# A change to a kernel

A Trainium2 kernel in Tile for eight cores. Each change is traced through the code before it is run; then its result is given, and at the end why.

## The inputs

From the reference program:

~~~python
kernel_name = 'mk_seq_preln_d1_jaxref_r8_38cda3'
_drawn_inputs = setup_float32
def setup_float32(seed: int=0):
    np.random.seed(seed)
    _w = jnp.asarray
    def _L0_attn_setup():
        import jax, jax.numpy as jnp
        import numpy as np
        HEADS, D_MODEL, D_V = (16, 128, 64)
        D_K = D_MODEL // HEADS
        key = jax.random.key(0)
        k1, k2, k3, k4, k5 = jax.random.split(key, 5)
        B, T = (2, 256)
        s = 1.0 / np.sqrt(D_MODEL)
        return {'x': jax.random.normal(k1, (B, T, D_MODEL), dtype=jnp.float32), 'Wq': jax.random.normal(k2, (D_MODEL, HEADS * D_K), dtype=jnp.float32) * s, 'Wk': jax.random.normal(k3, (D_MODEL, HEADS * D_K), dtype=jnp.float32) * s, 'Wv': jax.random.normal(k4, (D_MODEL, HEADS * D_V), dtype=jnp.float32) * s, 'Wo': jax.random.normal(k5, (HEADS * D_V, D_MODEL), dtype=jnp.float32) * (1.0 / np.sqrt(HEADS * D_V))}
    _L0_attn_in = _L0_attn_setup()
    def _L0_ffn_setup():
        import jax, jax.numpy as jnp
        import numpy as np
        NUM_EXPERTS = 8
        EXPERT_CAPACITY = 2.0
        key = jax.random.key(0)
        k1, k2, k3, k4 = jax.random.split(key, 4)
        B, T, C, H, E = (4, 512, 128, 512, NUM_EXPERTS)
        x = jax.random.normal(k1, (B, T, C), jnp.float32)
        gate_w = jax.random.normal(k2, (C, E), jnp.float32) * 0.02
        w1 = jax.random.normal(k3, (E, C, H), jnp.float32) * 0.02
        w2 = jax.random.normal(k4, (E, H, C), jnp.float32) * 0.02
        return {'x': x, 'gate_w': gate_w, 'w1': w1, 'w2': w2}
    _L0_ffn_in = _L0_ffn_setup()
    _d = {'L0_attn_x': _L0_attn_in['x'], 'L0_attn_Wq': _L0_attn_in['Wq'], 'L0_attn_Wk': _L0_attn_in['Wk'], 'L0_attn_Wv': _L0_attn_in['Wv'], 'L0_attn_Wo': _L0_attn_in['Wo'], 'L0_ffn_gate_w': _L0_ffn_in['gate_w'], 'L0_ffn_w1': _L0_ffn_in['w1'], 'L0_ffn_w2': _L0_ffn_in['w2']}
    _x0 = _d['L0_attn_x']
    _d['L0_attn_x'] = jax.random.normal(jax.random.fold_in(jax.random.key(0), 1), (16, 256, 128), dtype=_x0.dtype)
    del _x0
    return _d
def setup_float32(seed=0):
    import zlib
    import numpy as np
    out = dict(_drawn_inputs(seed))
    spreads = {}
    factors = {'L0_ffn_gate_w': 5.358, 'L0_ffn_w1': 4.79, 'L0_ffn_w2': 4.711}
    for name, (base, spread) in spreads.items():
        noise = np.random.default_rng([zlib.crc32(name.encode()), seed]).standard_normal(out[name].shape)
        drawn = base * np.exp(spread * noise) if base else spread * noise
        out[name] = jnp.asarray(drawn.astype(out[name].dtype))
    for name, factor in factors.items():
        out[name] = (out[name] * factor).astype(out[name].dtype)
    return out
def setup_inputs():
    return {k: jnp.asarray(v).astype(jnp.bfloat16) for k, v in setup_float32(0).items()}
~~~

## The kernel

This version passes the check below.

~~~python
import numpy as np
import ml_dtypes
import concourse.bass as bass
from concourse import mybir
F32 = mybir.dt.float32
BF = mybir.dt.bfloat16
I32 = mybir.dt.int32
ALU = mybir.AluOpType
ACT = mybir.ActivationFunctionType
AX = mybir.AxisListType
PSUM = bass.MemoryType.PSUM
D = 128
H = 16
DV = 64
E = 8
HID = 512
CAP = 64
NV = (2, 2, 2, 2)
NVS = sorted(set(NV))
KB = {2: ((0, 1), (2, 3)), 3: ((0, 1), (2,), (3,)), 4: ((0, 1), (2, 3)), 1: ((0,), (1,), (2, 3))}
KT = (0, 0)
ON_POOL = ("mk01", "mk03", "mk10", "mk13", )
ON_ACT = ("ct1", "ct2", "ct4", "ct5", "ct6", "x21", "ye01", "ye11", )
ON_DVE = ("kk1", "nk0", "nk1", "vE10", "vE20", "vE30", "vE31", "xT0", "xi01", "xi10", )
ORDER = (
    "xr0 xr1 xr3 xr2 vE01 vm11 kq0 vE11 lt1 mk00 mk01 gm0 vE00 S0 mk03 S1 lc1 e0 vm10 mk02 vm30 vE10 e1 S2 sel0 vE30 km1 e2 S3 sel1 kk1 vm20 kq1 "
    "ctx0 vE20 sel2 e3 S4 mk11 mk10 vm21 rc0 mk12 e4 S5 na0 sel3 dmyy gm1 vE21 mk13 S6 nb0 e5 vm31 sel4 gp ctx1 vE31 e6 S7 sel5 rc1 gd na1 e7 S8 "
    "sel6 gw gf nb1 tr0 e8 ctx2 sel7 ct0 S9 rc2 wo0 sel8 nb2 e9 tr1 na2 S10 ct1 ctx3 sel9 e10 tr2 rc3 wo1 na3 S11 ct2 sel10 nb3 S12 e11 wo2 IF "
    "ctx4 sel11 e12 tr3 rc4 S13 ct3 S14 sel12 e13 nb4 wo3 na4 x20 e14 S15 sel13 ctx5 bn0 T0 e15 sel14 rc5 tr4 xT0 xc0 ct4 nb5 gate0 na5 lv0 sel15 "
    "rs0 ctx6 mx0 xn0 sb0 tr5 rc6 wo4 ex0 nb6 ct5 rz1 sm0 na6 wo5 rr0 p0 ctx7 key0 tr6 nk0 rc7 kb000 ct6 nb7 na7 kb001 cV0010 wo6 cA0002 cV0001 "
    "tr7 kb011 cV0000 cA0003 ct7 cA0013 wt4 cV0011 wt5 cA0112 wo7 wt6 cA0103 wt7 kb010 cA0102 bn1 xT1 dmcx x21 cV0110 gate1 xc1 lv1 cV0100 cA0012 "
    "dmcx cV0101 rs1 cA0113 dmcx mx1 xn1 oh00 dmcx sb1 gat00 sp00 cV0111 ex1 xi00 oh01 tbl h001 sm1 rr1 sp01 gat01 p1 h000 key1 xi01 str00 nk1 "
    "kb100 sev00 ge000 kb101 ge001 cV1001 y000 cV1010 cA1002 kb110 cV1000 cA1012 cV1011 y001 cA1013 cV1101 h011 cA1003 cV1111 str01 ge011 ye00 "
    "h010 oh10 kb111 ge010 sev01 gat10 sp10 cV1100 cA1102 y010 xi10 cA1112 cb00 cV1110 cA1103 y011 h100 cA1113 str10 ye01 h101 oh11 ge100 cb01 "
    "sev10 ge101 sp11 gat11 oa0 y100 xi11 y101 h110 ye10 h111 ge110 str11 cb10 ge111 sev11 y110 y111 dmcx ye11 cb11 oa1 "
).split()
def input_shard_spec():
    return {"L0_attn_x": (("core_a", "core_b", "hbm"), None, None)}
def _consts(nc):
    i = np.arange(128)
    ident = np.eye(128, dtype=np.float32)
    slot = np.arange(CAP)
    sg = 2 * slot - 255
    iota = [np.stack([slot if w < nv else sg for w in range(4)], axis=1).reshape(-1) for nv in NVS] + [slot, sg]
    iota = np.broadcast_to(np.concatenate(iota), (128, (len(NVS) * 4 + 2) * CAP)).astype(np.float32)
    mean = np.full((128, 128), 1.0 / 128, np.float32)
    sel = np.zeros((128, E, 128), np.float32)
    for r in range(24):
        sel[r, r % 8, :] = 1.0
    cb = np.concatenate([ident, mean, iota, sel.reshape(128, -1)], axis=1).astype(ml_dtypes.bfloat16)
    qm = np.stack([((i // 8) % 4 == j) for j in range(4)], axis=1).astype(np.float32)
    eps = np.full((128, 1), 1e-5, np.float32)
    tie = np.stack([255 - 2 * i, 254 - 2 * i], axis=1).astype(np.int32)
    tie = np.repeat(tie[:, :, None], E, axis=2).reshape(128, 16).view(np.float32)
    hsum = ((i[:, None] // 8) == np.arange(H)[None, :]).astype(np.float32)
    cf = np.concatenate([qm, eps, tie, hsum, ident], axis=1).astype(np.float32)
    return nc.inline_tensor(np.ascontiguousarray(cb), name="cb"), nc.inline_tensor(np.ascontiguousarray(cf), name="cf")
def kernel(tc, ins, outs):
    nc = tc.nc
    x = ins["L0_attn_x"]
    out = outs[0]
    cb_d, cf_d = _consts(nc)
    V, A, G, T, S_ = nc.vector, nc.scalar, nc.gpsimd, nc.tensor, nc.sync
    with (
        tc.tile_pool(name="w", bufs=1) as wp,
        tc.tile_pool(name="pt", bufs=6) as ptp,
        tc.tile_pool(name="s", bufs=2) as sp,
        tc.tile_pool(name="ct", bufs=5) as ctp,
        tc.tile_pool(name="htp", bufs=5) as htp,
        tc.tile_pool(name="sl", bufs=1) as slp,
        tc.tile_pool(name="cx", bufs=2, space=PSUM) as pcx,
        tc.tile_pool(name="yy", bufs=1, space=PSUM) as py,
        tc.tile_pool(name="ms", bufs=1, space=PSUM) as pms,
    ):
        sc_cm = tc.tile_pool(name="sc", bufs=2, space=PSUM, reuse_waits="tile")
        psc = sc_cm.__enter__()
        class Early:
            def __init__(self, pool):
                self.pool, self.next = pool, None
            def early(self, name):
                if self.next is None:
                    self.next = self.pool.tile([128, 512], F32, name=name)
                return self.next
            def tile(self, shape, dt, name):
                t, self.next = self.next, None
                if t is None:
                    return self.pool.tile(shape, dt, name=name)
                return t[:] if dt == F32 else t[:].bitcast(dt)
        xlo = wp.tile([128, 2, D], BF, name="xlo")
        G.memset(xlo[:], 0.0)
        pcx, py, pms = Early(pcx), Early(py), Early(pms)
        def bank(pool, shape, dt, name):
            t = pool.tile([128, 2048 // (2 if dt == BF else 4)], dt, name=name)
            n = int(np.prod(shape[1:]))
            v = t[0 : shape[0], 0:n]
            if len(shape) == 3:
                v = v.rearrange("p (a b) -> p a b", b=shape[2])
            elif len(shape) == 4:
                v = v.rearrange("p (a b c) -> p a b c", b=shape[2], c=shape[3])
            return v
        A.preload_act_table_set("natural_log_exp_and_others")
        x_sb = wp.tile([128, 4, D], BF, name="x_sb")
        xp = wp.tile([128, 4, D], BF, name="xp")
        cb = wp.tile([128, 256 + (len(NVS) * 4 + 2) * CAP + E * 128], BF, name="cb")
        cf = wp.tile([128, 37], F32, name="cf")
        wq = wp.tile([128, 128], BF, name="wq")
        wk = wp.tile([128, 128], BF, name="wk")
        wv = wp.tile([128, H * DV], BF, name="wv")
        wo = wp.tile([128, 4, 2, D], BF, name="wo")
        gw = wp.tile([128, E], BF, name="gw")
        w1 = wp.tile([128, E, HID], BF, name="w1")
        w2 = wp.tile([128, E, 4, D], BF, name="w2")
        xr = x.rearrange("b (k p) c -> p (b k) c", p=128)
        S_.dma_start(out=x_sb[:, 0:2, :], in_=xr[:, 0:2, :])
        A.dma_start(out=cf[:], in_=cf_d[:, 0:37])
        G.dma_start(out=cb[:, 0:128], in_=cb_d[:, 0:128])
        S_.dma_start(out=wq[:], in_=ins["L0_attn_Wq"][:, :])
        S_.dma_start(out=wk[:], in_=ins["L0_attn_Wk"][:, :])
        S_.dma_start(out=x_sb[:, 2:4, :], in_=xr[:, 2:4, :])
        S_.dma_start(out=wv[:], in_=ins["L0_attn_Wv"][:, :])
        S_.dma_start(out=xp[:].rearrange("p (b k) c -> p b (k c)", b=2), in_=x.rearrange("b (p k) c -> p b (k c)", p=128))
        wod = ins["L0_attn_Wo"].rearrange("(pr f j d) c -> f d j pr c", pr=2, f=2, j=4, d=64)
        for f in range(2):
            for pr in range(2):
                S_.dma_start(out=wo[64 * f : 64 * f + 64, :, pr, :], in_=wod[f, :, :, pr, :])
        S_.dma_start(out=gw[:], in_=ins["L0_ffn_gate_w"][:, :])
        S_.dma_start(out=cb[:, 128:], in_=cb_d[:, 128:])
        S_.dma_start(out=w1[:], in_=ins["L0_ffn_w1"].rearrange("e c h -> c e h"))
        S_.dma_start(out=w2[:], in_=ins["L0_ffn_w2"].rearrange("e (k p) c -> p e k c", p=128))
        ident = cb[:, 0:128]
        mean = cb[:, 128:256]
        iota = {nv: cb[:, 256 + 256 * k : 512 + 256 * k].rearrange("p (s e) -> p s e", e=4) for k, nv in enumerate(NVS)}
        slots = cb[:, 256 + 256 * len(NVS) : 256 + 256 * len(NVS) + 2 * CAP].rearrange("p (u s) -> p u s", u=2)
        sel = cb[0:24, 256 + 256 * len(NVS) + 2 * CAP :].rearrange("p (e m) -> p e m", m=128)
        qmask = cf[:, 0:4]
        eps = cf[:, 4:5]
        hsum = cf[:, 21:37]
        tie = cf[:, 5:21].rearrange("p (a e) -> p a e", e=E)
        identf_t = wp.tile([128, 128], F32, name="identf")
        S_.dma_start(out=identf_t[:], in_=cf_d[:, 37:165])
        identf = identf_t[:]
        def stats(src, tag):
            st = sp.tile([128, 2, 6], F32, name="st" + tag)
            mv = sp.tile([128, 2, 2], F32, name="mv" + tag)
            lv = sp.tile([128, 2], F32, name="lv" + tag)
            rs = sp.tile([128, 2], F32, name="rs" + tag)
            for i in range(2):
                V.bn_stats(out=st[:, i, :], in_=src(i))
            for i in range(2):
                V.bn_aggr(out=mv[:, i, :], in_=st[:, i, :])
            A.activation(lv[:], mv[:, :, 1], ACT.Ln, bias=eps)
            A.activation(rs[:], lv[:], ACT.Exp, scale=-0.5)
            return mv, rs
        def apply(dst, src, mv, rs):
            for i in range(2):
                V.tensor_scalar(
                    out=dst[:, i, :], in0=src(i), scalar1=mv[:, i, 0:1], scalar2=rs[:, i : i + 1],
                    op0=ALU.subtract, op1=ALU.mult,
                )
        zz = wp.tile([128, 512], BF, name="zz")
        V.memset(zz[:], 0.0)
        dum = wp.tile([128, 1], F32, name="dum")
        neg = wp.tile([128, 1], F32, name="neg")
        V.memset(neg[:], -1.0)
        kq = wp.tile([128, 2, 2, 256], BF, name="kq")
        xres = wp.tile([128, 4, D], F32, name="xres")
        qm = wp.tile([128, 4, 512], BF, name="qm")
        v = wp.tile([128, 4, H, DV + 1], BF, name="v")
        x2 = wp.tile([128, 4, D], F32, name="x2")
        G.memset(v[:, :, :, DV : DV + 1], 1.0)
        xnT = [None, None]
        def warm(n):
            dm = psc.tile([128, 2, 512], F32, name="sc")[:, 0, :]
            for _ in range(n):
                T.matmul(dm, lhsT=zz[:, 0:128], rhs=zz[:], start=True, stop=True)
        xnb = [None, None]
        lnst = [None, None]
        def ln_stats(b):
            lnst[b] = stats(lambda i: x_sb[:, 2 * b + i, :], "1")
        def ln_apply(b):
            xnb[b] = sp.tile([128, 2, D], BF, name="xn")
            apply(xnb[b], lambda i: x_sb[:, 2 * b + i, :], *lnst[b])
        def ln_transpose(b, pool, name):
            tp = bank(pool, [128, 2, 128], BF, name)
            for i in range(2):
                T.transpose(tp[:, i, :], xnb[b][:, i, :], ident)
            xnT[b] = sp.tile([128, 2, 128], BF, name="xt")
            V.tensor_copy(xnT[b][:], tp)
        def qk_mm(b, which, pool, name):
            p = bank(pool, [128, 256], F32, name)
            T.matmul(p, lhsT=(wq if which == "q" else wk)[:], rhs=xnT[b][:].rearrange("p a b -> p (a b)"), start=True, stop=True)
            return p
        def q_mask(b, j, src, eng=None):
            ts = slice(256 * b, 256 * b + 256)
            if eng is G:
                G.tensor_tensor(out=qm[:, j, ts], in0=src, in1=qmask[:, j : j + 1].to_broadcast([128, 256]), op=ALU.mult)
                return
            V.tensor_scalar(out=qm[:, j, ts], in0=src, scalar1=qmask[:, j : j + 1], scalar2=None, op0=ALU.mult)
        def v_mm(i, hh, pool, name):
            vps = bank(pool, [128, 8, 64], F32, name)
            T.matmul(vps.rearrange("p h d -> p (h d)"), lhsT=xnT[i // 2][:, i % 2, :], rhs=wv[:, hh * 512 : (hh + 1) * 512], start=True, stop=True)
            return vps
        def v_ev(i, hh, vps, eng):
            dst = v[:, i, 8 * hh : 8 * hh + 8, 0:DV]
            if eng is A:
                A.copy(dst, vps)
            else:
                V.tensor_copy(dst, vps)
        def scores(b, j, half):
            sc = psc.tile([128, 2, 512], F32, name="sc")
            t0 = b * 256
            for u in range(2):
                g = half * 2 + u
                rows = slice(32 * g, 32 * g + 32)
                T.matmul(sc[:, u, 128:384], lhsT=kq[rows, b, 0, 0:128], rhs=qm[rows, j, t0 : t0 + 256], start=True, stop=True)
                T.matmul(sc[:, u, 0:128], lhsT=kq[rows, b, 0, 128:256], rhs=qm[rows, j, t0 + 128 : t0 + 256], start=True, stop=True)
            return sc
        def probs(sc):
            pt = ptp.tile([128, 2, 384], BF, name="pt")
            A.activation(pt[:], sc[:, :, 0:384], ACT.Exp, scale=8.0 ** -0.5)
            dg = pt[:, :, 0:256].rearrange("p a (k q) -> p a k q", q=128)
            G.affine_select(
                out=dg, in_=dg, pattern=[[0, 2], [0, 2], [1, 128]], compare_op=ALU.is_ge, fill=0.0, base=0, channel_multiplier=-1,
            )
            return pt
        def ctx_mm(b, j, pts, pool=None, nm="cx", guard=None):
            cxs = []
            for q in range(2):
                raw = (pool or pcx).tile([128, 512], F32, name=nm)
                cx = raw[:, 0 : 4 * (DV + 1)].rearrange("p (a b) -> p a b", b=DV + 1)
                if guard is not None and q == 0:
                    T.matmul(raw[0:1, 320 : 320 + H], lhsT=guard[:], rhs=hsum, start=True, stop=True)
                    T.matmul(raw[:, 344 : 344 + E], lhsT=mean, rhs=gw[:], start=True, stop=True)
                    cxs.append((raw[0:1, 320 : 320 + H], raw[:, 344 : 344 + E]))
                for g in range(4):
                    h = 4 * g + j
                    pt, u = pts[g // 2], g % 2
                    if q == 0:
                        T.matmul(cx[:, g, :], lhsT=pt[:, u, 128:256], rhs=v[:, 2 * b, h, :], start=True, stop=True)
                    else:
                        T.matmul(cx[:, g, :], lhsT=pt[:, u, 256:384], rhs=v[:, 2 * b, h, :], start=True, stop=False)
                        T.matmul(cx[:, g, :], lhsT=pt[:, u, 0:128], rhs=v[:, 2 * b + 1, h, :], start=False, stop=True)
                cxs.append(cx)
            return cxs
        def norm(cxs):
            cn = sp.tile([128, 2, 4, DV], BF, name="cn")
            rd = sp.tile([128, 2, 4], F32, name="rd")
            for q in range(2):
                V.reciprocal(rd[:, q], cxs[q][:, :, DV])
            for q in range(2):
                V.tensor_tensor(out=cn[:, q], in0=cxs[q][:, :, 0:DV], in1=rd[:, q].unsqueeze(2).to_broadcast([128, 4, DV]), op=ALU.mult)
            return cn
        def ctx_tr(cn):
            tp = bank(pms, [128, 2, 256], BF, "ms")
            for q in range(2):
                for pr in range(2):
                    T.transpose(tp[:, pr, 128 * q : 128 * q + 128], cn[:, q, 2 * pr : 2 * pr + 2, :].rearrange("p a d -> p (a d)"), ident)
            return tp
        def ct_ev(tp, eng=None):
            ct = ctp.tile([128, 2, 256], BF, name="ct")
            (A.copy if eng is A else V.tensor_copy)(ct[:], tp)
            return ct
        def wo_mm(y, j, ct):
            for q in range(2):
                for pr in range(2):
                    T.matmul(
                        y[:, q, :], lhsT=ct[:, pr, q : q + 255 : 2], rhs=wo[:, j, pr, :],
                        start=(j == 0 and pr == 0 and q == 0), stop=(j == 3 and pr == 1), skip_group_check=True,
                    )
        o_sb = [wp.tile([128, 2 * D], BF, name=f"o_sb{b}") for b in range(2)]
        def onehot(st, qd, nv):
            V.tensor_tensor(
                out=st["S"][:, qd],
                in0=iota[nv].unsqueeze(1).to_broadcast([128, 2, CAP, 4]),
                in1=st["vb", qd][:].unsqueeze(2).to_broadcast([128, 2, CAP, 4]), op=ALU.is_equal,
            )
        def p_onehot(st, qd, nv):
            st["Sp", qd] = sp.tile([128, 2, 4, CAP], BF, name="Sp")
            G.tensor_tensor(
                out=st["Sp", qd][:], in0=st["S"][:, qd].rearrange("p i s e -> p i e s"),
                in1=st["p"][:, :, 4 * qd : 4 * qd + 4].unsqueeze(3).to_broadcast([128, 2, 4, CAP]), op=ALU.mult,
            )
        def gather(st, qd, pool, nm):
            xb = pool.tile([128, 512], F32, name=nm)
            for i in range(2):
                T.matmul(xb[:, 0:256], lhsT=st["xn2"][:, i, :], rhs=st["S"][:, qd, i].rearrange("p s e -> p (s e)"), start=(i == 0), stop=(i == 1))
            st["xb", qd] = xb
        def evac(eng, dst, src):
            (A.copy if eng is A else V.tensor_copy)(dst, src)
        def xin_ev(st, qd, eng):
            xb = st["xb", qd]
            evac(eng, st["xin"][:, 4 * qd : 4 * qd + 4, :], xb[:, 0:256].rearrange("p (s e) -> p e s", e=4))
        def s_tr(st, qd, pool, nm):
            tp = bank(pool, [128, 2, 256], BF, nm)
            for c in range(2):
                for i in range(2):
                    T.transpose(tp[:, c, 128 * i : 128 * i + 128], st["Sp", qd][:, i, 2 * c : 2 * c + 2, :].rearrange("p e s -> p (e s)"), ident)
            st["tp", qd] = tp
        def s_ev(st, qd, eng):
            evac(eng, st["spt"][:, 2 * qd : 2 * qd + 2, :], st["tp", qd])
        def h_mm(st, qd, half, dst):
            for w in range(2):
                e = 4 * qd + 2 * half + w
                for hc in range(4):
                    T.matmul(dst[:, w, hc, :], lhsT=w1[:, e, hc * 128 : (hc + 1) * 128], rhs=st["xin"][:, e, :], start=True, stop=True)
        def y_mm(st, qd, half, ht, yp):
            for k in range(4):
                for u in range(2):
                    e = 4 * qd + 2 * half + u
                    T.matmul(yp[64 * u : 64 * u + 64, half, :], lhsT=ht[:, u, k, :], rhs=w2[:, e, k, :], start=(k == 0), stop=(k == 3))
        def y_ev(st, qd, yp, eng):
            evac(eng, st["ys"][:, 2 * qd : 2 * qd + 2, :], yp)
        def combine(st, qd, op):
            for c in (2 * qd, 2 * qd + 1):
                for i in range(2):
                    T.matmul(op[:, i, :], lhsT=st["spt"][:, c, 128 * i : 128 * i + 128], rhs=st["ys"][:, c, :], start=(c == 0 and i == 0), stop=(c == 3), skip_group_check=True)
        def o_add(b, op, eng=None):
            (eng or V).tensor_tensor(out=o_sb[b][:], in0=op.rearrange("p a c -> p (a c)"), in1=x2[:, 2 * b : 2 * b + 2, :].rearrange("p a c -> p (a c)"), op=ALU.add)
        SAFE = 60.0
        safe_bits = int(np.float32(SAFE * 8.0 ** 0.5).view(np.int32))
        absm = wp.tile([128, 2, 2], F32, name="absm")
        def guard_max(b):
            V.tensor_reduce(out=absm[:, b, :], in_=kq[:, b], axis=AX.X, op=ALU.max, apply_absolute_value=True)
        def guard_prod():
            mx = wp.tile([128, 2], F32, name="gmx")
            V.tensor_tensor(out=mx[:], in0=absm[:, 0, :], in1=absm[:, 1, :], op=ALU.max)
            pr = wp.tile([128, 1], F32, name="gpr")
            V.tensor_tensor(out=pr[:], in0=mx[:, 0:1], in1=mx[:, 1:2], op=ALU.mult)
            return pr
        def slow_attention():
            sl = lambda shape, dt, name: slp.tile(shape, dt, name=name)
            cm = sl([128, 2, 256], F32, "scm")
            G.memset(cm[:], 0.0)
            for qb in range(2):
                G.affine_select(out=cm[:, qb, :], in_=cm[:, qb, :], pattern=[[-1, 256]], compare_op=ALU.is_ge, fill=-3e38, base=qb, channel_multiplier=2)
            wos = sl([64, H, D], BF, "swos")
            S_.dma_start(out=wos[:], in_=ins["L0_attn_Wo"].rearrange("(h d) c -> d h c", d=DV))
            with tc.For_i(0, 2, 1) as b, tc.For_i(0, 2, 1) as qb, tc.For_i(0, H, 1) as h:
                qh = sl([128, 128], BF, "sqh")
                kk = sl([128, 256], BF, "skk")
                vh = sl([128, 2, DV], BF, "svh")
                wh = sl([64, D], BF, "swh")
                V.tensor_tensor(out=qh[:], in0=kq[:].rearrange("p b w (t k) -> p b w k t", k=2)[:, bass.ds(b, 1), 1, bass.ds(qb, 1), :].rearrange("p a o t -> p (a o t)"), in1=hsum[:, bass.ds(h, 1)].to_broadcast([128, 128]), op=ALU.mult)
                V.tensor_copy(kk[:], kq[:, bass.ds(b, 1), 0, :].rearrange("p a t -> p (a t)"))
                V.tensor_copy(vh[:], v[:, bass.ds(2 * b, 2), bass.ds(h, 1), 0:DV].rearrange("p a o d -> p a (o d)"))
                V.tensor_copy(wh[:], wos[:, bass.ds(h, 1), :].rearrange("p a c -> p (a c)"))
                sps = bank(pcx, [128, 256], F32, "cx")
                T.matmul(sps, lhsT=qh[:], rhs=kk[:], start=True, stop=True)
                ss = sl([128, 256], F32, "ss")
                V.scalar_tensor_tensor(out=ss[:], in0=sps, scalar=8.0 ** -0.5, in1=cm[:, bass.ds(qb, 1), :].rearrange("p a t -> p (a t)"), op0=ALU.mult, op1=ALU.add)
                nm = sl([128, 1], F32, "snm")
                V.tensor_reduce(out=nm[:], in_=ss[:], axis=AX.X, op=ALU.max, negate=True)
                den = sl([128, 1], F32, "sden")
                A.activation(ss[:], ss[:], ACT.Exp, bias=nm[:], accum_out=den[:])
                rd = sl([128, 1], F32, "srd")
                V.reciprocal(rd[:], den[:])
                pn = sl([128, 256], BF, "spn")
                V.tensor_scalar(out=pn[:], in0=ss[:], scalar1=rd[:], scalar2=None, op0=ALU.mult)
                tp = bank(pms, [128, 2, 128], BF, "ms")
                for k in range(2):
                    T.transpose(tp[:, k, :], pn[:, 128 * k : 128 * k + 128], ident)
                pT = sl([128, 2, 128], BF, "spT")
                V.tensor_copy(pT[:], tp)
                cps = bank(pcx, [DV, 128], F32, "cx")
                for k in range(2):
                    T.matmul(cps, lhsT=vh[:, k, :], rhs=pT[:, k, :], start=(k == 0), stop=(k == 1))
                cT = sl([DV, 128], BF, "scT")
                V.tensor_copy(cT[:], cps)
                yps = bank(pms, [128, D], F32, "ms")
                T.matmul(yps, lhsT=cT[:], rhs=wh[:], start=True, stop=True)
                xo = xres[:, bass.ds(2 * b + qb, 1), :].rearrange("p a c -> p (a c)")
                V.tensor_tensor(out=xo, in0=yps, in1=xo, op=ALU.add)
        def run(g, n=99):
            for _ in range(n):
                if next(g, 1) == 1:
                    return
        ALLE = {mybir.EngineType.PE, mybir.EngineType.Activation, mybir.EngineType.DVE, mybir.EngineType.Pool}
        states = [{}, {}]
        gwc = wp.tile([128, E], F32, name="gwc")
        with tc.manual_schedule(engines=ALLE), nc.allow_low_precision(reason="integer counts of at most 256 are exact in bf16"):
            warm(10)
            ln_stats(0)
            ln_apply(0)
            ln_stats(1)
            ln_transpose(0, pms, "ms")
            ln_apply(1)
            warm(1)
            kp = qk_mm(0, "k", pcx, "cx")
            qp = qk_mm(0, "q", pcx, "cx")
            v00 = v_mm(0, 0, py, "yy")
            v01 = v_mm(0, 1, pms, "ms")
            A.copy(kq[:, 0, 0, :], kp)
            F = {}
            C = {}
            pk_box = []
            pt, cts = {}, {}
            xnT[1] = sp.tile([128, 2, 128], BF, name="xt")
            seq = [(b, j, h) for b in range(2) for j in range(4) for h in range(2)]
            x2v = lambda b: x2[:, 2 * b : 2 * b + 2, :]
            FILL = 0
            for i, h, t in ((0, 0, v00), (0, 1, v01)):
                C["v", i, h] = t
            def f_kq0():
                V.tensor_copy(kq[:, 0, 1, :], qp)
            def f_mk(b, j):
                e = G if f"mk{b}{j}" in ON_POOL else V
                if e is G:
                    q_mask(b, j, kq[:, b, 1, :], G)
                else:
                    q_mask(b, j, kq[:, b, 1, :])
            def f_vm(i, h):
                pool, nm = {(1, 1): (pcx, "cx"), (1, 0): (py, "yy")}.get((i, h), (pms, "ms"))
                C["v", i, h] = v_mm(i, h, pool, nm)
            def f_vE(i, h):
                v_ev(i, h, C["v", i, h], V if f"vE{i}{h}" in ON_DVE else A)
            def f_lt1():
                C["lt"] = bank(pms, [128, 2, 128], BF, "ms")
                for i in range(2):
                    T.transpose(C["lt"][:, i, :], xnb[1][:, i, :], ident)
            def f_lc1():
                (A.copy if "lc1" in ON_ACT else V.tensor_copy)(xnT[1][:], C["lt"])
            def f_km1():
                C["km"] = bank(py, [128, 2, 256], F32, "yy")
                for i, w in enumerate((wk, wq)):
                    T.matmul(C["km"][:, i, :], lhsT=w[:], rhs=xnT[1][:].rearrange("p a b -> p (a b)"), start=True, stop=True)
            def f_kc1(which, nm):
                (V.tensor_copy if nm in ON_DVE else A.copy)(kq[:, 1, which, :], C["km"][:, which, :])
            def f_gd():
                raw = pms.tile([128, 1024], BF, name="ms")[:, 0:128].bitcast(F32)
                T.matmul(raw[0:1, 0:H], lhsT=C["gp"][:], rhs=hsum, start=True, stop=True)
                T.matmul(raw[:, 32 : 32 + E], lhsT=mean, rhs=gw[:], start=True, stop=True)
                C["gd"] = raw
            fl = wp.tile([1, 1], F32, name="gfl")
            def f_gp():
                C["gp"] = guard_prod()
            F["kq0"] = f_kq0
            F["lt1"], F["lc1"], F["km1"] = f_lt1, f_lc1, f_km1
            F["kk1"], F["kq1"] = (lambda: f_kc1(0, "kk1")), (lambda: f_kc1(1, "kq1"))
            F["gm0"], F["gm1"], F["gp"], F["gd"] = (lambda: guard_max(0)), (lambda: guard_max(1)), f_gp, f_gd
            F["gf"] = lambda: V.tensor_reduce(out=fl[:], in_=C["gd"][0:1, 0:H], axis=AX.X, op=ALU.max)
            F["gw"] = lambda: V.tensor_tensor(out=gwc[:], in0=gw[:], in1=C["gd"][:, 32 : 32 + E], op=ALU.subtract)
            def f_if():
                bad = nc.values_load(fl[:].bitcast(I32), min_val=0, max_val=2 ** 31 - 1)
                with tc.If(bad > safe_bits, preferred_fallthrough_block=True):
                    slow_attention()
                    V.memset(v[:, :, :, 0:DV], 0.0)
                    V.memset(kq[:], 0.0)
                    V.memset(qm[:], 0.0)
                    for k in (8, 9, 10, 11):
                        V.memset(pt[k][:], 1.0)
                    V.memset(C["cn", 3][:], 0.0)
                    V.memset(C["y0"], 0.0)
                    V.tensor_copy(xp[:, 2:4, :], xres[:, 2:4, :])
                    V.tensor_tensor(out=xlo[:], in0=xres[:, 2:4, :], in1=xp[:, 2:4, :], op=ALU.subtract)
                    V.memset(C["sc", 12][:], 0.0)
            F["IF"] = f_if
            def pk_pool():
                if not pk_box:
                    sc_cm.__exit__(None, None, None)
                    cm = tc.tile_pool(name="pk", bufs=4, space=PSUM, reuse_waits="tile")
                    pk_box.extend([cm, Early(cm.__enter__())])
                return pk_box[1]
            def reg(name, f, *a):
                F[name] = lambda: f(*a)
            def f_S(k):
                C["sc", k] = scores(*seq[k])
            def f_e(k):
                t = ptp.tile([128, 2, 384], BF, name="pt")
                A.activation(t[:], C["sc", k][:, :, 0:384], ACT.Exp, scale=8.0 ** -0.5)
                pt[k] = t
            def f_sel(k):
                dg = pt[k][:, :, 0:256].rearrange("p a (k q) -> p a k q", q=128)
                G.affine_select(out=dg, in_=dg, pattern=[[0, 2], [0, 2], [1, 128]], compare_op=ALU.is_ge, fill=0.0, base=0, channel_multiplier=-1)
            def f_ctx(J):
                C["cx", J] = ctx_mm(J // 4, J % 4, [pt[2 * J], pt[2 * J + 1]])
            def f_rc(J):
                C["cn", J] = sp.tile([128, 2, 4, DV], BF, name="cn")
                C["rd", J] = sp.tile([128, 2, 4], F32, name="rd")
                for q in range(2):
                    V.reciprocal(C["rd", J][:, q], C["cx", J][q][:, :, DV])
            def f_n(J, q):
                c, rd = C["cn", J], C["rd", J]
                V.tensor_tensor(out=c[:, q], in0=C["cx", J][q][:, :, 0:DV], in1=rd[:, q].unsqueeze(2).to_broadcast([128, 4, DV]), op=ALU.mult)
            def f_tr(J):
                C["tp", J] = ctx_tr(C["cn", J])
            def f_ct(J, eng):
                cts[J] = ct_ev(C["tp", J], eng)
            def f_wo(J):
                if J == 0:
                    C["yb"] = py.tile([128, 512], F32, name="yy")
                    C["y0"] = C["yb"][:, 0:256].rearrange("p (a c) -> p a c", c=D)
                if J == 4:
                    raw = py.tile([128, 512], F32, name="yy")
                    C["y1"] = raw[:, 0:256].rearrange("p (a c) -> p a c", c=D)
                    C["yT1"] = raw[:, 256:512]
                wo_mm(C[f"y{J // 4}"], J % 4, cts[J])
            def f_wt(J):
                for pr in range(2):
                    T.matmul(C["yT1"], lhsT=wo[:, J % 4, pr, :], rhs=cts[J][:, pr, :], start=False, stop=False, skip_group_check=True)
            def f_rz(b):
                for src in (xp[:, 2:4, :], xlo[:]):
                    T.matmul(C["y1"].rearrange("p a c -> p (a c)"), lhsT=ident, rhs=src.rearrange("p a c -> p (a c)"), start=False, stop=False, skip_group_check=True)
                    for k in range(2):
                        T.matmul(C["yT1"][:, k::2], lhsT=src[:, k, :], rhs=ident, start=False, stop=False, skip_group_check=True)
            def f_x2(b):
                if b == 1:
                    evac(A if "x21" in ON_ACT else V, x2v(b), C["y1"])
                    return
                V.tensor_tensor(out=x2v(b), in0=C[f"y{b}"], in1=xres[:, 2 * b : 2 * b + 2, :], op=ALU.add)
            for k in range(4):
                reg(f"xr{k}", lambda k: G.tensor_copy(xres[:, k, :], xp[:, k, :]), k)
            for b in range(2):
                for j in range(4):
                    reg(f"mk{b}{j}", f_mk, b, j)
            for i in range(4):
                for h in range(2):
                    reg(f"vm{i}{h}", f_vm, i, h)
                    reg(f"vE{i}{h}", f_vE, i, h)
            for k in range(16):
                reg(f"S{k}", f_S, k)
                reg(f"e{k}", f_e, k)
                reg(f"sel{k}", f_sel, k)
            for J in range(8):
                reg(f"ctx{J}", f_ctx, J)
                reg(f"rc{J}", f_rc, J)
                reg(f"na{J}", f_n, J, 0)
                reg(f"nb{J}", f_n, J, 1)
                reg(f"tr{J}", f_tr, J)
                reg(f"ct{J}", f_ct, J, A if f"ct{J}" in ON_ACT else V)
                reg(f"wo{J}", f_wo, J)
                reg(f"wt{J}", f_wt, J)
            reg("rz1", f_rz, 1)
            sb = lambda shape, dt, name: sp.tile(shape, dt, name=name)
            def chain_ops(b):
                st = states[b]
                x2b = lambda i: x2[:, 2 * b + i, :]
                def f_T():
                    st["xtp"] = bank(py, [128, 2, 128], F32, "yy")
                    for i in range(2):
                        T.transpose(st["xtp"][:, i, :], x2b(i), identf)
                def f_bn():
                    bst, st["mv"] = sb([128, 2, 6], F32, "st2"), sb([128, 2, 2], F32, "mv2")
                    for i in range(2):
                        V.bn_stats(out=bst[:, i, :], in_=C["y1"][:, i, :] if b else x2b(i))
                    for i in range(2):
                        V.bn_aggr(out=st["mv"][:, i, :], in_=bst[:, i, :])
                def f_xT():
                    st["x2T"] = sb([128, 2, 128], F32, "x2T")
                    (V.tensor_copy if f"xT{b}" in ON_DVE else A.copy)(
                        st["x2T"][:], C["yT1"].rearrange("p (t i) -> p i t", i=2) if b else st["xtp"]
                    )
                def f_gate():
                    st["gp"] = bank(pms if b else py, [128, 2, E], F32, "ms" if b else "yy")
                    for i in range(2):
                        T.matmul(st["gp"][:, i, :], lhsT=st["x2T"][:, i, :], rhs=gwc[:], start=True, stop=True)
                def f_lv():
                    st["lv"] = sb([128, 2], F32, "lv2")
                    A.activation(st["lv"][:], st["mv"][:, :, 1], ACT.Ln, bias=eps)
                def f_rs():
                    st["rs"] = sb([128, 2], F32, "rs2")
                    A.activation(st["rs"][:], st["lv"][:], ACT.Exp, scale=-0.5)
                def f_mx():
                    st["mx"] = sb([128, 2], F32, "mx")
                    V.tensor_reduce(out=st["mx"][:], in_=st["gp"], axis=AX.X, op=ALU.max)
                def f_sb():
                    st["ex"] = sb([128, 2, E], F32, "ex")
                    for i in range(2):
                        V.tensor_scalar(out=st["ex"][:, i, :], in0=st["gp"][:, i, :], scalar1=st["mx"][:, i : i + 1], scalar2=st["rs"][:, i : i + 1], op0=ALU.subtract, op1=ALU.mult)
                def f_ex():
                    A.activation(st["ex"][:], st["ex"][:], ACT.Exp)
                def f_sm():
                    st["sm"] = sb([128, 2], F32, "sm")
                    V.tensor_reduce(out=st["sm"][:], in_=st["ex"][:], axis=AX.X, op=ALU.add)
                def f_rr():
                    st["rsm"] = sb([128, 2], F32, "rsm")
                    V.reciprocal(st["rsm"][:], st["sm"][:])
                def f_p():
                    st["p"] = sb([128, 2, E], F32, "p")
                    V.scalar_tensor_tensor(
                        out=st["p"][:], in0=st["ex"][:], scalar=1e-30, in1=st["rsm"][:].unsqueeze(2).to_broadcast([128, 2, E]), op0=ALU.max, op1=ALU.mult
                    )
                def f_key():
                    st["key"] = sb([128, 2, E], F32, "key")
                    V.scalar_tensor_tensor(
                        out=st["key"][:].bitcast(I32), in0=st["p"][:].bitcast(I32), scalar=-256, in1=tie.bitcast(I32), op0=ALU.bitwise_and, op1=ALU.bitwise_or
                    )
                def f_nk():
                    st["nkey"] = sb([128, 2, E], F32, "nkey")
                    (V if f"nk{b}" in ON_DVE else G).tensor_tensor(out=st["nkey"][:], in0=st["key"][:], in1=neg[:].to_broadcast([128, 2 * E]).rearrange("p (a e) -> p a e", e=E), op=ALU.mult)
                def f_xc():
                    st["xc"] = sb([128, 2, D], F32, "xc")
                    G.tensor_tensor(out=st["xc"][:], in0=x2v(b), in1=st["mv"][:, :, 0:1].to_broadcast([128, 2, D]), op=ALU.subtract)
                def f_xn():
                    st["xn2"] = sb([128, 2, D], BF, "xn2")
                    (V if f"xn{b}" in ON_DVE else G).tensor_tensor(out=st["xn2"][:], in0=st["xc"][:], in1=st["rs"][:].unsqueeze(2).to_broadcast([128, 2, D]), op=ALU.mult)
                def f_ka():
                    st["k3"] = sb([128, 2, 3, E], BF, "k3")
                    hi = st["key"][:].bitcast(BF).rearrange("p a (e h) -> p a e h", h=2)[:, :, :, 1]
                    (V if f"ka{b}" in ON_DVE else G).tensor_copy(st["k3"][:, :, 0, :], hi)
                def f_ra():
                    hi = st["key"][:].bitcast(BF).rearrange("p a (e h) -> p a e h", h=2)[:, :, :, 1]
                    st["r1"] = sb([128, 2, E], F32, "r1")
                    V.tensor_tensor(out=st["r1"][:], in0=st["key"][:], in1=hi, op=ALU.subtract)
                def f_kbb():
                    hi = st["r1"][:].bitcast(BF).rearrange("p a (e h) -> p a e h", h=2)[:, :, :, 1]
                    V.tensor_copy(st["k3"][:, :, 1, :], hi)
                def f_kc():
                    hi = st["r1"][:].bitcast(BF).rearrange("p a (e h) -> p a e h", h=2)[:, :, :, 1]
                    V.tensor_tensor(out=st["k3"][:, :, 2, :], in0=st["r1"][:], in1=hi, op=ALU.subtract)
                def f_ktr():
                    st["ktp"] = bank(pms, [24, 2, 128], BF, "ms")
                    for i in range(2):
                        T.transpose(st["ktp"][:, i, :], st["k3"][:, i].rearrange("p a e -> p (a e)"), ident)
                def f_ktc():
                    st["kt"] = sb([24, 256], BF, "kt")
                    (V.tensor_copy if f"ktc{b}" in ON_DVE else A.copy)(st["kt"][:], st["ktp"].rearrange("p a b -> p (a b)"))
                for nm, f in dict(ka=f_ka, ra=f_ra, kbb=f_kbb, kc=f_kc, ktr=f_ktr, ktc=f_ktc, T=f_T, bn=f_bn, xT=f_xT, gate=f_gate, lv=f_lv, rs=f_rs, mx=f_mx, sb=f_sb, ex=f_ex, sm=f_sm, rr=f_rr, p=f_p, key=f_key, nk=f_nk, xc=f_xc, xn=f_xn).items():
                    reg(f"{nm}{b}", f)
                reg(f"x2{b}", f_x2, b)
            def expert_ops(b, q):
                st = states[b]
                nv = NV[2 * b + q]
                def f_kb(u):
                    kb = bank(pk_pool(), [128, 2, 256], F32, "pk")
                    for k, w in enumerate(KB[nv][u]):
                        e = 4 * q + w
                        if KT[b]:
                            T.matmul(kb[:, k, :], lhsT=sel[:, e, :], rhs=st["kt"][:], start=True, stop=True)
                        for i in range(0 if KT[b] else 2):
                            T.transpose(kb[:, k, 128 * i : 128 * i + 128], st["key"][:, i, e : e + 1].to_broadcast([128, 128]), identf)
                        st["kb", q, w] = kb[:, k, :]
                def vb():
                    if ("vb", q) not in st:
                        st["vb", q] = sp.tile([128, 2, 4], BF, name="vb")
                    return st["vb", q]
                def f_c(i, w):
                    e = 4 * q + w
                    src, dst = st["kb", q, w], vb()[:, i, w : w + 1]
                    if w < nv:
                        jk = sp.tile([128, 256], BF, name="jkv")
                        V.tensor_scalar(out=jk[:], in0=src, scalar1=st["key"][:, i, e : e + 1], scalar2=0.0, op0=ALU.is_gt, op1=ALU.add, accum_out=dst)
                    else:
                        jk = sp.tile([128, 256], BF, name="jka")
                        A.activation(jk[:], src, ACT.Sign, bias=st["nkey"][:, i, e : e + 1], accum_out=dst)
                def f_h(f):
                    st["h", q, f] = bank(pk_pool(), [128, 2, 4, CAP], F32, "pk")
                    h_mm(st, q, f, st["h", q, f])
                def f_ge(f):
                    st["ht", q, f] = htp.tile([128, 2, 4, CAP], BF, name="ht")
                    A.activation(st["ht", q, f][:], st["h", q, f], ACT.Gelu)
                def f_y(f):
                    if f == 0:
                        st["yp", q] = bank(py, [128, 2, D], F32, "yy")
                    y_mm(st, q, f, st["ht", q, f], st["yp", q])
                def f_ye():
                    y_ev(st, q, st["yp", q], A if f"ye{b}{q}" in ON_ACT else V)
                def f_cb():
                    if "op" not in st:
                        st["op"] = bank(pcx, [128, 2, D], F32, "cx")
                    combine(st, q, st["op"])
                for u in range(len(KB[nv])):
                    reg(f"kb{b}{q}{u}", f_kb, u)
                for u in range(2):
                    reg(f"h{b}{q}{u}", f_h, u)
                    reg(f"ge{b}{q}{u}", f_ge, u)
                    reg(f"y{b}{q}{u}", f_y, u)
                for i in range(2):
                    for w in range(4):
                        reg(f"c{'V' if w < nv else 'A'}{b}{q}{i}{w}", f_c, i, w)
                reg(f"oh{b}{q}", onehot, st, q, nv)
                reg(f"gat{b}{q}", gather, st, q, pcx, "cx")
                reg(f"xi{b}{q}", xin_ev, st, q, V if f"xi{b}{q}" in ON_DVE else A)
                reg(f"str{b}{q}", s_tr, st, q, pms, "ms")
                reg(f"sev{b}{q}", s_ev, st, q, A if f"sev{b}{q}" in ON_ACT else V)
                reg(f"sp{b}{q}", p_onehot, st, q, nv)
                reg(f"ye{b}{q}", f_ye)
                reg(f"cb{b}{q}", f_cb)
            for b in range(2):
                chain_ops(b)
                for q in range(2):
                    expert_ops(b, q)
                st = states[b]
                st["S"] = sp.tile([128, 2, 2, CAP, 4], BF, name="S")
                st["xin"] = sp.tile([128, E, CAP], BF, name="xin")
                st["spt"] = sp.tile([128, 4, 256], BF, name="spt")
                st["ys"] = sp.tile([128, 4, D], BF, name="ys")
                reg(f"oa{b}", lambda b=b: o_add(b, states[b]["op"]))
            reg("tbl", lambda: A.activation(dum[:], states[1]["ex"][:, 0, 0:1], ACT.Gelu))
            def f_dm(nm):
                pool = dict(cx=pcx, ms=pms, yy=py, pk=pk_box[1] if pk_box else None)[nm]
                T.matmul(pool.early(nm)[:], lhsT=zz[:, 0:128], rhs=zz[:], start=True, stop=True)
            for nm in ("cx", "ms", "yy", "pk"):
                reg("dm" + nm, f_dm, nm)
            for name in ORDER:
                F[name]()
        pk_box[0].__exit__(None, None, None)
        every = [wp.tile([128, 8, 2 * D], BF, name=f"every{b}") for b in range(2)]
        ov = out.rearrange("(r b) (p k) c -> b p r (k c)", b=2, p=128)
        with tc.collective(replica_groups=[list(range(8))], shared_outs=[every[0][:], every[1][:]], sems=2) as cc:
            for b in range(2):
                cc.remote_dma_broadcast_einops(every[b][:], o_sb[b][:], remote_sem=cc.sems[b], repeat="R p f -> S p R f")
            for b in range(2):
                cc.wait_inc(cc.sems[b], 16, acquire=[every[b][:]])
                nc.sync.dma_start(out=ov[b], in_=every[b][:])
~~~

## The check

Each version is built for the chip and then run in the instruction-level simulator with its race detector on. The run must end, and the outputs must be finite and agree with the reference within bounds. A version can fail by a data race, a semaphore race, a deadlock, NaN or inf, wrong values, a read of memory that it has not written, or a refusal by the build. The simulator fills memory that was never written with NaN and refuses most reads of bytes that still belong to an earlier tile. Tile gives a tile its slot at its first write; tiles of one tag take their slots in the order in which the code first writes them, while other ready work may be reordered; a deadlock over slots is found when the kernel is built. The race detector takes semaphore waits and drains, with what follows from them, as order. Queue order serves between TensorE's matmuls and transposes, except in the row-tile case below; on another engine it does not order a compute instruction's write after an earlier compute instruction's read, whatever the distance. It also counts as data races, when nothing orders them, two engines on one PSUM bank and 32-partition quadrant, reads included; two matmuls from different row tiles of one tiling mode into one bank and quadrant; and two Pool instructions in which different Q7 cores both read or both write the same 16 partitions, the cores being counted from each operand's start partition. A wait on an engine's compute instruction covers its earlier compute instructions. Most reads of SBUF or PSUM bytes last written under another tensor's name are refused, padding included.

## Change 1, to the kernel above

~~~diff
--- before.py
+++ after.py
@@ -19,20 +19,20 @@
 NVS = sorted(set(NV))
 KB = {2: ((0, 1), (2, 3)), 3: ((0, 1), (2,), (3,)), 4: ((0, 1), (2, 3)), 1: ((0,), (1,), (2, 3))}
 KT = (0, 0)
-ON_POOL = ("mk01", "mk03", "mk10", "mk13", )
-ON_ACT = ("ct1", "ct2", "ct4", "ct5", "ct6", "x21", "ye01", "ye11", )
-ON_DVE = ("kk1", "nk0", "nk1", "vE10", "vE20", "vE30", "vE31", "xT0", "xi01", "xi10", )
+ON_POOL = ("mk02", "mk03", "mk10", "mk11", "mk12", )
+ON_ACT = ("ct5", "ct6", "lc1", "sev10", "x21", "ye11", )
+ON_DVE = ("kk1", "nk0", "nk1", "vE10", "vE20", "vE21", "vE30", "vE31", "xT1", "xi00", "xi10", )
 ORDER = (
-    "xr0 xr1 xr3 xr2 vE01 vm11 kq0 vE11 lt1 mk00 mk01 gm0 vE00 S0 mk03 S1 lc1 e0 vm10 mk02 vm30 vE10 e1 S2 sel0 vE30 km1 e2 S3 sel1 kk1 vm20 kq1 "
-    "ctx0 vE20 sel2 e3 S4 mk11 mk10 vm21 rc0 mk12 e4 S5 na0 sel3 dmyy gm1 vE21 mk13 S6 nb0 e5 vm31 sel4 gp ctx1 vE31 e6 S7 sel5 rc1 gd na1 e7 S8 "
-    "sel6 gw gf nb1 tr0 e8 ctx2 sel7 ct0 S9 rc2 wo0 sel8 nb2 e9 tr1 na2 S10 ct1 ctx3 sel9 e10 tr2 rc3 wo1 na3 S11 ct2 sel10 nb3 S12 e11 wo2 IF "
-    "ctx4 sel11 e12 tr3 rc4 S13 ct3 S14 sel12 e13 nb4 wo3 na4 x20 e14 S15 sel13 ctx5 bn0 T0 e15 sel14 rc5 tr4 xT0 xc0 ct4 nb5 gate0 na5 lv0 sel15 "
-    "rs0 ctx6 mx0 xn0 sb0 tr5 rc6 wo4 ex0 nb6 ct5 rz1 sm0 na6 wo5 rr0 p0 ctx7 key0 tr6 nk0 rc7 kb000 ct6 nb7 na7 kb001 cV0010 wo6 cA0002 cV0001 "
-    "tr7 kb011 cV0000 cA0003 ct7 cA0013 wt4 cV0011 wt5 cA0112 wo7 wt6 cA0103 wt7 kb010 cA0102 bn1 xT1 dmcx x21 cV0110 gate1 xc1 lv1 cV0100 cA0012 "
-    "dmcx cV0101 rs1 cA0113 dmcx mx1 xn1 oh00 dmcx sb1 gat00 sp00 cV0111 ex1 xi00 oh01 tbl h001 sm1 rr1 sp01 gat01 p1 h000 key1 xi01 str00 nk1 "
-    "kb100 sev00 ge000 kb101 ge001 cV1001 y000 cV1010 cA1002 kb110 cV1000 cA1012 cV1011 y001 cA1013 cV1101 h011 cA1003 cV1111 str01 ge011 ye00 "
-    "h010 oh10 kb111 ge010 sev01 gat10 sp10 cV1100 cA1102 y010 xi10 cA1112 cb00 cV1110 cA1103 y011 h100 cA1113 str10 ye01 h101 oh11 ge100 cb01 "
-    "sev10 ge101 sp11 gat11 oa0 y100 xi11 y101 h110 ye10 h111 ge110 str11 cb10 ge111 sev11 y110 y111 dmcx ye11 cb11 oa1 "
+    "xr2 xr3 xr0 xr1 vE01 vm11 kq0 vE00 lt1 mk01 mk02 mk00 vE11 gm0 vm10 mk03 S0 lc1 vE10 S1 e0 vm30 vE30 km1 e1 sel0 S2 kk1 vm31 kq1 S3 sel1 "
+    "vE31 e2 mk12 gm1 ctx0 e3 sel2 vm21 mk13 rc0 S4 vE21 mk10 S5 e4 dmyy na0 sel3 vm20 nb0 e5 S6 sel4 vE20 ctx1 mk11 gp e6 S7 rc1 tr0 sel5 nb1 "
+    "na1 e7 S8 sel6 ct0 ctx2 e8 sel7 gd rc2 wo0 gw gf S9 na2 S10 sel8 nb2 e9 tr1 ctx3 ct1 e10 S11 sel9 rc3 wo1 nb3 tr2 na3 e11 sel10 S12 ct2 wo2 "
+    "IF sel11 e12 tr3 ctx4 ct3 S13 rc4 sel12 S14 na4 e13 wo3 nb4 dmms x20 ctx5 e14 sel13 bn0 T0 S15 xT0 sel14 rc5 tr4 lv0 na5 e15 gate0 xc0 nb5 "
+    "ct4 rs0 ctx6 sel15 mx0 sb0 tr5 xn0 rc6 ct5 wo4 na6 rz1 ex0 nb6 wo5 sm0 ctx7 rr0 p0 tr6 key0 rc7 kb010 nk0 ct6 nb7 na7 kb001 cV0100 tr7 "
+    "cA0002 cV0101 wo6 kb011 ct7 cA0003 cV0111 cA0013 rt1 cV0110 wo7 cA0112 wt4 bn1 wt5 cA0113 wt6 wt7 cA0102 xc1 kb000 xT1 x21 lv1 gate1 cA0103 "
+    "cV0010 cV0000 rs1 dmcx cA0012 xn1 mx1 dmcx oh01 sb1 gat01 sp01 cV0011 ex1 xi01 cV0001 tbl h011 sm1 oh00 h010 rr1 str01 p1 sp00 gat00 key1 "
+    "sev01 kb110 ge011 nk1 xi00 kb101 ge010 cV1111 str00 cV1100 cA1002 h001 cV1110 kb100 cA1013 sev00 ge001 y010 cV1101 y011 cV1011 cA1012 h000 "
+    "cV1000 cA1003 dmcx cV1010 ge000 kb111 ye01 cV1001 y000 cA1113 oh10 y001 cA1112 ye00 gat10 sp10 cA1103 cb00 xi10 cA1102 cb01 h100 oa0 h101 "
+    "oh11 ge100 str10 gat11 ge101 sp11 y100 xi11 y101 sev10 h110 ye10 h111 ge110 str11 cb10 ge111 sev11 y110 y111 dmcx ye11 cb11 oa1 "
 ).split()
 def input_shard_spec():
     return {"L0_attn_x": (("core_a", "core_b", "hbm"), None, None)}
@@ -492,7 +492,6 @@
                 if J == 4:
                     raw = py.tile([128, 512], F32, name="yy")
                     C["y1"] = raw[:, 0:256].rearrange("p (a c) -> p a c", c=D)
-                    C["yT1"] = raw[:, 256:512]
                 wo_mm(C[f"y{J // 4}"], J % 4, cts[J])
             def f_wt(J):
                 for pr in range(2):
@@ -500,8 +499,11 @@
             def f_rz(b):
                 for src in (xp[:, 2:4, :], xlo[:]):
                     T.matmul(C["y1"].rearrange("p a c -> p (a c)"), lhsT=ident, rhs=src.rearrange("p a c -> p (a c)"), start=False, stop=False, skip_group_check=True)
+            def f_rt(b):
+                C["yT1"] = pcx.tile([128, 512], F32, name="cx")[:, 0:256]
+                for n, src in enumerate((xp[:, 2:4, :], xlo[:])):
                     for k in range(2):
-                        T.matmul(C["yT1"][:, k::2], lhsT=src[:, k, :], rhs=ident, start=False, stop=False, skip_group_check=True)
+                        T.matmul(C["yT1"][:, k::2], lhsT=src[:, k, :], rhs=ident, start=(n == 0 and k == 0), stop=False, skip_group_check=True)
             def f_x2(b):
                 if b == 1:
                     evac(A if "x21" in ON_ACT else V, x2v(b), C["y1"])
@@ -530,6 +532,7 @@
                 reg(f"wo{J}", f_wo, J)
                 reg(f"wt{J}", f_wt, J)
             reg("rz1", f_rz, 1)
+            reg("rt1", f_rt, 1)
             sb = lambda shape, dt, name: sp.tile(shape, dt, name=name)
             def chain_ops(b):
                 st = states[b]
~~~

### Trace

1. The diff, hunk by hunk.
- `ON_POOL`, `ON_ACT`, `ON_DVE`: engines of the masks, `lc1`, `sev10`, `ye01`, `xT0`, `xT1`, `vE21`, `xi00`, `xi01`, `ct1`, `ct2` and `ct4`.
- `ORDER`: the whole issue sequence is new. It adds `rt1` and `dmms`, and moves many names; all pool tags are touched.
- `f_wo`: `C["yT1"]` is no longer the upper half of the `yy` bank.
- `f_rz`: keeps only the two matmuls into `C["y1"]`. A new `f_rt` takes a `cx` tile for `C["yT1"]`, with `start=(n == 0 and k == 0)`.
- `reg("rt1", f_rt, 1)`: the new name.

2. Engine sets. Does any Pool operand land in PSUM? `mk02`, `mk11`, `mk12` on Pool read `kq[:, b, 1, :]` and `qmask`, both SBUF, and write `qm`, which is SBUF. `lc1` looks for its name in `ON_ACT` and becomes `A.copy` from PSUM to SBUF, which ScalarE may do. `xT0` on ScalarE and `xT1` on VectorE read PSUM, both allowed. These are legal.

3. Is the new `yT1` accumulation right? `rt1` issues four matmuls of 128 columns at stride 2.
- n=0, k=0: `start` true, columns 0, 2, ..., 254. The Trainium skill's PSUM page says the first matmul's flag clears the has-written bits of the whole bank on the quadrants written, here all four, and overwrites the named columns.
- n=0, k=1: columns 1, 3, ..., 255, bits clear, so overwrite.
- n=1: both sets of columns have their bits set, so `xlo` is added.
- `wt4` to `wt7` then add onto 0:256.
`rt1` stands before `wt4` in `ORDER`, so the name exists. The accumulation is right.

4. Does `y1` still start well? `wo4` has `start` true for j=0, pr=0, q=0 and clears the `yy` bank; `rz1` comes after `wo4` and adds. `wo7` precedes `bn1`. While `bn1` reads `yy`, `wt5` to `wt7` write a `cx` bank, so that pair no longer meets.

5. Slots of `cx` (two).
- `kp` and `qp` leave through the first copy and `kq0`. `vm11` leaves through `vE11`, before `ctx0`.
- Each `ctxJ` comes after `rc`, `na`, `nb` of J-1; a middle trip: `rc4`, `na4`, `nb4` precede `ctx5`. Last: `nb6` precedes `ctx7`.
- `rt1` comes after `nb7 na7`, so a slot is free. `dmcx` takes the other one, and `gat01` consumes that early tile. `gat00` needs `yT1` gone; its reader `xT1` is earlier.
- The later `dmcx` follows `xi01` and serves `gat10`; `cb00` follows `xi00`; `gat11` follows `xi10` and `oa0`.
No cycle appears.

6. Slots of `yy` and `ms` (one each).
- `yy`: v00, `vm10` after `vE00`, `km1` after `vE10`, `dmyy` after `kq1`, then `wo0`; `T0` after `x20`; `gate0` after `xT0`; `wo4` after `sb0`; `y010` after `x21` and `bn1`; `y000` after `ye01`; `y100` after `ye00`.
- `ms`: `lt1` after `vE01`, `vm30` after `lc1`, `vm31` after `vE30`, `vm21` after `vE31`, `vm20` after `vE21`, `tr0` after `vE20`, `gd` after `ct0`, `tr1` after `gw`. `dmms` follows `ct3`; `tr4` receives that same tile through `t[:].bitcast(dt)`, 2048 bytes per partition either way. `gate1` follows `ct7`; `str01` follows `sb1`.
All hold.

7. Scores and probabilities. `S2` follows `e0`, `S9` follows `e7`, `S15` follows `e13`, so two `sc` slots suffice. With six `pt` slots, `e6` needs `ctx0`, `e12` needs `ctx3`, `e14` needs `ctx4`; each is earlier. At `IF`, `e11`, `S12`, `nb3`, `na3` and `wo2` have been issued, so every tile that the slow branch clears has a name.

8. `pk` slots (four). `kb010`, `kb001`, `kb011`, `kb000` fill them. `h011` needs the readers of `kb010`: `cV0100 cV0101 cV0111 cV0110`, all earlier. `h010` needs one more free slot: the readers of `kb011`, the last being `cA0103`, are earlier. `oh01` follows all eight counts of q=1, `cA0103` being the last.

9. Batch 1 chain: is each operand written before it is read? The sequence is `wt4 bn1 wt5 cA0113 wt6 wt7 cA0102 xc1 kb000 xT1 x21 lv1 gate1`.
- `bn1` reads `C["y1"]` in PSUM, complete after `wo7`.
- `xc1` is `G.tensor_tensor(out=st["xc"][:], in0=x2v(b), in1=st["mv"]...)`. With b=1, `x2v(1)` is `x2[:, 2:4, :]`, in SBUF.
- Who writes that? `evac(A if "x21" in ON_ACT else V, x2v(b), C["y1"])`, run as `x21`.
In the new `ORDER`, `xc1` stands before `x21`, with `kb000` and `xT1` between. The old one had `x21 cV0110 gate1 xc1`.

10. Could another instruction have filled `x2[:, 2:4, :]` first? `x2` is allocated once from `wp` with no memset. `x20` writes `x2[:, 0:2, :]` only. The slow branch writes `xp`, `xlo`, `v`, `kq`, `qm`, `pt`, the norm, `y0` and `sc`, not `x2`. No writer exists.

11. Could the scheduler move `xc1` behind `x21`? Dependencies are recorded in the order in which the code traces instructions, and `F[name]()` runs along `ORDER`. So `x21` is recorded as a write after the read by `xc1`, which makes `x21` wait for `xc1`. The read is therefore before the write on every schedule, and it is not a race.

12. Consequence. The bytes hold the simulator's NaN fill. `xc1` carries it to `xn1`, the gathers of batch 1, the experts and `o_sb[1]`. The root is an unwritten read; NaN would be its later sign.

13. Weighing. The bank move of `yT1`, the slots and the engine choices close. The certain fault on every schedule is `xc1` reading 512 bytes of `x2` per partition (2 × 128 BF-normalisation inputs, held as F32, so in fact 1024 bytes) that only `x21` writes later. The forecast is a failure by a read of never-written memory, with NaN on the way as the second possible label.

Verdict before the run: it reads memory that it has not written, or goes out of bounds (chance of passing: 3 in 100).

### Result

The version read memory that it had not written, or went out of bounds.

~~~text
concourse.bass_interp.WorkerFailure: Worker process crashed during simulation: 1 (exit code 1), 2 (exit code 1), 3 (exit code 1), 4 (exit code 1), 5 (exit code 1), 6 (exit code 1), 7 (exit code 1), 8 (exit code 1)
Worker 1 raised RuntimeError: Attempt to read data for sbuf tensor x2_165 (id: 26) accessed memory that's uninitialized
(The other workers' errors are in this exception's `raised`, and on stderr.)
~~~

## Trying a fix

Step 9 already found this: the uninitialized SBUF tensor `x2_165`, id 26, is `x2`, whose batch 1 half `xc1` reads before `x21` writes it. All eight workers crash; worker 1's error is printed. The repair must issue `xc1` after `x21`.

~~~diff
--- before.py
+++ after.py
@@ -29,5 +29,5 @@
     "IF sel11 e12 tr3 ctx4 ct3 S13 rc4 sel12 S14 na4 e13 wo3 nb4 dmms x20 ctx5 e14 sel13 bn0 T0 S15 xT0 sel14 rc5 tr4 lv0 na5 e15 gate0 xc0 nb5 "
     "ct4 rs0 ctx6 sel15 mx0 sb0 tr5 xn0 rc6 ct5 wo4 na6 rz1 ex0 nb6 wo5 sm0 ctx7 rr0 p0 tr6 key0 rc7 kb010 nk0 ct6 nb7 na7 kb001 cV0100 tr7 "
-    "cA0002 cV0101 wo6 kb011 ct7 cA0003 cV0111 cA0013 rt1 cV0110 wo7 cA0112 wt4 bn1 wt5 cA0113 wt6 wt7 cA0102 xc1 kb000 xT1 x21 lv1 gate1 cA0103 "
+    "cA0002 cV0101 wo6 kb011 ct7 cA0003 cV0111 cA0013 rt1 cV0110 wo7 cA0112 wt4 bn1 wt5 cA0113 wt6 wt7 cA0102 kb000 xT1 x21 xc1 lv1 gate1 cA0103 "
     "cV0010 cV0000 rs1 dmcx cA0012 xn1 mx1 dmcx oh01 sb1 gat01 sp01 cV0011 ex1 xi01 cV0001 tbl h011 sm1 oh00 h010 rr1 str01 p1 sp00 gat00 key1 "
     "sev01 kb110 ge011 nk1 xi00 kb101 ge010 cV1111 str00 cV1100 cA1002 h001 cV1110 kb100 cA1013 sev00 ge001 y010 cV1101 y011 cV1011 cA1012 h000 "
~~~

With `xc1` directly behind `x21`, its Pool read waits for the ScalarE write, and `xn1` still follows both `xc1` and `rs1`. The move takes no slot, and neither name allocates PSUM. The other names in the new `ORDER` find their operands written and their slots released. What remains is a fault hidden so far, in the bitcast `dmms` tile or in the `yT1` group on its own `cx` bank; both look sound. Chance of passing: 90 in 100.

The patched version passed the check.

The run confirms that tracing `xc1` behind `x21` cures the fault: the read now waits for the write, and no further fault shows in the simulator. The patched version was not run on a chip. Neither feared fault, in the `dmms` tile or in the `yT1` group, appeared. The patch gives up only the freedom of `xc1` to run before `x21`, which was the fault itself; the rest of the change stands.

## Why change 1 failed

Dependencies follow the order in which the code traces instructions, here the loop `F[name]()` over `ORDER`; a write traced after a read cannot supply it. That rule is Tile's, and the refusal of an unwritten read comes from the check. Before the change, `x21 cV0110 gate1 xc1` protected these lines. On a chip (not run) `xc1` would subtract the mean from leftover SBUF bytes, and batch 1's expert input would be wrong.

The trace in hindsight. The forecast of the trace was right, by the real cause. Steps 9 to 11 decided it: `xc1` before `x21`, no other writer of `x2[:, 2:4, :]`, and a dependency that fixes the read first.

Step 13 is false where it says "512 bytes of `x2` per partition"; 2 × 128 × 4 is 1024, which the same sentence then gives. Step 12's "`xc1` carries it to `xn1`" did not come about: the simulator stopped at the read. Step 10's list of what the slow branch writes leaves out `xres` and the branch's own tiles; none of them is `x2`, so its conclusion stands.

The recounted orders for `cx`, `yy`, `ms`, `pt` and `pk` in steps 5 to 8 agree with the printed `ORDER`, and the patch leaves them as they were. The patched version was built and passed, so no deadlock over slots exists there. It keeps `f_rt` and the `dmms` tile, so step 3's accumulation and step 6's shared tile hold in the simulator.

To carry over. When an issue list is reordered, check for every name, moved or not, that the instruction that writes each of its operands still comes earlier in the trace. A statistic read from `y1` in PSUM does not show that the copy of `y1` in `x2` has been written.
